# A change to a kernel

A Trainium2 kernel in raw Bass. Each change is traced through the code before it is run; then its result is given, and at the end why.

## The inputs

From the reference program:

~~~python
kernel_name = 'mk_vit_tower_cls_d1_tok_img768_r4_0d3323'
~~~

The reference program's inputs, by name, type and shape:

~~~text
x: float32 [16, 128, 128, 3]
cls_tok: float32 [1, 1, 192]
L0_tok_W: float32 [768, 192]
L0_tok_b: float32 [192]
L0_attn_w_qkv: float32 [192, 768]
L0_attn_temp: float32 [12, 1]
L0_attn_w_out: float32 [768, 192]
L0_attn_b_out: float32 [192]
L0_ffn_ln1_g: float32 [192]
L0_ffn_ln1_b: float32 [192]
L0_ffn_W1: float32 [768, 192]
L0_ffn_b1: float32 [768]
L0_ffn_ln2_g: float32 [768]
L0_ffn_ln2_b: float32 [768]
L0_ffn_W2: float32 [192, 768]
L0_ffn_b2: float32 [192]
L0_ffn_sparsity: float32 []
~~~

## The kernel

This version passes the check below. Parts that the changes do not touch are left out, as marked.

~~~python
from contextlib import ExitStack
import numpy as np
import concourse.bass as bass
from concourse import mybir
from concourse.alu_op_type import AluOpType as ALU
ACT = mybir.ActivationFunctionType
AX = mybir.AxisListType
F32 = mybir.dt.float32
BF16 = mybir.dt.bfloat16
I32 = mybir.dt.int32
F16 = mybir.dt.float16
U16 = mybir.dt.uint16
P = 128
# ... lines 14 to 16 left out
D = 192
HALF = D // 2
HID = 768
C = HID // P
HEADS = 12
IPT = P // PATCHES
TILES = BATCH // IPT
EPS = 1e-5
N_W = HID * D
WCOLS = N_W // P
HI_ROUNDS = 15
LO_ROUNDS = 16
ROUNDS = HI_ROUNDS + LO_ROUNDS
FOLD = SEQ // 2
BIG = 3.0e38
ROUND_MAGIC = 1.5 * 2.0 ** 23
# ... lines 33 to 41 stand in the diff
def head_row(h):
    c = h // 2
    return 32 * (c % 4) + 2 * (c // 4) + h % 2
def vit_block(nc, x_t, cls_tok, tok_w, rows3, w_qkv, temp_cols, w_out, ln1_gb, w1_flat, w1_t, b1,
              ln2_gb, w2_t, sparsity, head_cols, rows_ident, out):
    ctx = ExitStack()
    with ctx:
        def sb(name, shape, dt=F32):
            return ctx.enter_context(nc.sbuf_tensor(name, shape, dt))
        def pb(name, shape, dt=F32):
            return ctx.enter_context(nc.psum_tensor(name, shape, dt))
        def sem(name):
            return ctx.enter_context(nc.semaphore(name))
        x_sb = sb("x_sb", [P, TILES, C, P])
        tokw_sb = sb("tokw_sb", [P, C, D])
        rows3_sb = sb("rows3_sb", [P, 3, D])
        tokb_sb, bout_sb, b2_sb = (rows3_sb[:, i, :] for i in range(3))
        wqkv_sb = sb("wqkv_sb", [HALF, 2, HID])
        wout_sb = sb("wout_sb", [P, C, D])
# ... lines 61 to 68 left out
        ones = sb("ones", [P, P])
# ... lines 70 to 73 left out
        h0 = sb("h0", [P, TILES, D])
        h0c = sb("h0c", [BATCH, D])
        hn = sb("hn", [P, 2, D])
# ... lines 77 to 99 left out
        h1 = sb("h1", [P, TILES, D])
        h1c = sb("h1c", [BATCH, D])
        yn = sb("yn", [P, 2, D])
        ync = sb("ync", [BATCH, D])
# ... lines 104 to 107 left out
        w1q = sb("w1q", [HALF + 1, 2, HID])
        w1t_sb = sb("w1t_sb", [HALF, 2, HID])
# ... lines 110 to 117 stand in the diff
        crow = sb("crow", [P, D])
        gl = sb("gl", [P, 2, C, P + BATCH])
# ... lines 120 to 123 left out
        fin = sb("fin", [P, 2, D])
        w1f_sb = sb("w1f_sb", [P, WCOLS])
        w2f_sb = sb("w2f_sb", [P, C, D])
        w2f = w2f_sb[:, :, :].rearrange("p c n -> p (c n)")
        flat = [w1f_sb[:, :], w2f]
        absw = sb("absw", [P, 2, WCOLS])
        hi16 = sb("hi16", [P, 2, WCOLS], U16)
        lo16 = sb("lo16", [P, 2, WCOLS], U16)
        wide = sb("wide", [P, 2, WCOLS])
        cmask = sb("cmask", [P, 2, WCOLS], BF16)
        asum = sb("asum", [P, 2])
        part = sb("part", [P, 4], F16)
        signs = sb("signs", [P, WCOLS - ONES_COLS], BF16)
        cand_off = sb("cand_off", [P, 2])
        cand = sb("cand", [P, 2])
        turn = sb("turn", [P, 2])
        stepc = sb("stepc", [P, 1])
# ... lines 141 to 146 stand in the diff
        ps_w = pb("ps_w", [P, 2, 512])
        ps_b = pb("ps_b", [P, 2, 512])
        ps_l = pb("ps_l", [P, 512])
        ps_o = pb("ps_o", [P, 512])
        ps_t = pb("ps_t", [P, 512])
# ... lines 152 to 157 stand in the diff
        row_in = sem("row_in")
        flat_in = [sem("w1_flat_in"), sem("w2_flat_in")]
        q_in = sem("q_in")
        wqkv_in = sem("wqkv_in")
        attn_in = sem("attn_in")
        ffn_in = sem("ffn_in")
        memsets = sem("memsets")
        ones_set = sem("ones_set")
        tok_done = sem("tok_done")
        h0_ready = sem("h0_ready")
# ... lines 168 to 216 left out
        abs_done = sem("abs_done")
        halves_ready = sem("halves_ready")
        q_step = sem("q_step")
        cand_ready = sem("cand_ready")
        mask_ready = sem("mask_ready")
        part_done = sem("part_done")
        part_copied = sem("part_copied")
# ... lines 224 to 237 stand in the diff
        rows_done = sem("rows_done")
        rows_ready = sem("rows_ready")
        N_ATTN = 3
        N_FFN = 4
        CLS = TILES
# ... lines 243 to 250 stand in the diff
            return t, CLS_WITH if t == CLS else t, col, n, h1c[:] if t == CLS else h1[:, t, :]
        def last_job(t):
# ... lines 253 to 255 left out
        def stores_before(i, j):
            return sum(1 if t == CLS else IPT for t, _, _ in JOBS[i:j:2])
        @block.sync
        def _(sp):
            sp.dma_start(x_sb[:, 0], x_t[0]).then_inc(x_in[0], 16)
            sp.dma_start(flat[0], w1_flat).then_inc(flat_in[0], 16)
            sp.dma_start(h0c[:], cls_tok.partition_broadcast(BATCH)).then_inc(row_in, 16)
            sp.dma_start(rows3_sb[:], rows3.partition_broadcast(P)).then_inc(row_in, 16)
# ... lines 264 to 268 left out
            sp.dma_start(w1t_sb[:], w1_t).then_inc(ffn_in, 16)
            sp.dma_start(w1q[HALF:HALF + 1, 1, :], b1).then_inc(ffn_in, 16)
            sp.dma_start(ln1gb_sb[:], ln1_gb).then_inc(ffn_in, 16)
            sp.dma_start(ln2gb_sb[:], ln2_gb).then_inc(ffn_in, 16)
            for i, (t, _, n) in enumerate(JOBS):
# ... lines 274 to 280 left out
            for i in range(2):
                sp.wait_ge(stored[i], 16 * stores_before(i, NJ))
# ... lines 283 to 289 stand in the diff
            return ps_w if j % 2 == 0 else ps_b
        def contract_bank(j):
            return ps_t if j % 2 == 0 else ps_o
# ... lines 293 to 295 left out
        def _(pe):
            def count(r, both=False):
                pe.wait_ge(mask_ready, r + 1)
                for m in range(2):
                    chunks = MCH if both or m == 0 else ONES_CH
                    for k in range(chunks):
                        last = nc.tensor.matmul(cnt_part[:, m:m + 1], cmask[:, m, k * P:(k + 1) * P],
                                                twos_bf[:, 0:1], start=(k == 0), stop=(k == chunks - 1))
                last.then_inc(part_done, 1)
            def total(r, both=False):
                pe.wait_ge(part_copied, r + 1)
                if not both:
                    nc.tensor.matmul(cnt_all, ones_bf[:], half_n[:], start=True, stop=False)
                    nc.tensor.matmul(cnt_all, ones_bf[:], part[:, 0:2], start=False, stop=False)
                    last = nc.tensor.matmul(cnt_all, ones_bf[:], part[:, 2:4], start=False, stop=True)
                else:
                    last = nc.tensor.matmul(cnt_all, ones_bf[:], part[:, 0:4:3], start=True, stop=True)
                last.then_inc(count_done, 1)
            def embed(t, ks):
# ... lines 315 to 322 stand in the diff
                    last = nc.tensor.matmul(dst, x_sb[:, t, k, :], tokw_sb[:, k, :],
                                            start=(k == 0), stop=(k == C - 1))
                if ks[-1] == C - 1:
                    last.then_inc(tok_done, 1)
# ... lines 327 to 335 left out
            def project(t, cs):
                if cs[0] == 0:
                    pe.wait_ge(hT_ready, t + 2)
                    if t == 0:
                        pe.wait_ge(wqkv_in, 16)
                    else:
                        pe.wait_ge(w_copied, t)
                n = P + 1 if t == 0 else P
                at = t * P + (t > 0)
                for c in cs:
                    for k in range(2):
                        last = nc.tensor.matmul(ps_w[:, c // 3, (c % 3) * n:(c % 3 + 1) * n],
                                                wqkv_sb[:, k, c * P:(c + 1) * P], hT_all[:, k, at:at + n],
                                                start=(k == 0), stop=(k == 1))
                if cs[-1] == C - 1:
# ... lines 351 to 357 stand in the diff
                        j = 2 * (c % 3) + b
                        g = 32 * (c % 4)
                        last = nc.tensor.matmul(ps_l[g:g + 32, b * SEQ:(b + 1) * SEQ],
# ... lines 361 to 363 left out
            def spread(t, cs):
                if cs[0] == 0:
                    pe.wait_ge(pi_ready, t + 1)
                    if t == 0:
                        pe.wait_ge(h0_ready, TILES)
# ... lines 369 to 371 left out
                for c in cs:
                    last = nc.tensor.matmul(ps_b[:, c // 3, (c % 3) * 2 * (SEQ + 1):(c % 3 + 1) * 2 * (SEQ + 1)],
# ... lines 374 to 377 left out
            def combine(t, cs):
# ... lines 379 to 384 left out
                for c in cs:
                    last = nc.tensor.matmul(ps_o[:, 0:D], oT[:, t % 2, c, :], wout_sb[:, c, :],
# ... lines 387 to 389 left out
            def combine_cls():
                pe.wait_ge(ocls_ready, TILES)
                pe.wait_ge(h1_ready, TILES)
                for c in range(C):
                    last = nc.tensor.matmul(ps_o[0:BATCH, 0:D], ocls[:, c, :], wout_sb[:, c, :],
                                            start=(c == 0), stop=(c == C - 1))
                last.then_inc(out_done, 1)
            def beta_row():
                pe.wait_ge(tern_step, 4)
                pe.wait_ge(bet_ready, 1)
                for c in range(C):
                    nc.tensor.matmul(ps_t[:, 0:D], bet_b[:, c, :], w2q[:, c, :], start=(c == 0), stop=(c == C - 1))
            def column_sums():
                pe.wait_ge(w2g_ready, C)
                for c in range(C):
                    last = nc.tensor.matmul(ps_t[:, D:2 * D], ones[:], w2g[:, c, 0:D],
# ... lines 406 to 425 left out
            def hidden(t):
                n = width(t)
                pe.wait_ge(yT_ready, 2 * (t + 1))
                if t == 0:
                    pe.wait_ge(tern_step, 2)
# ... lines 431 to 441 left out
            def contract(i):
# ... lines 443 to 451 left out
                for c in range(C):
                    nc.tensor.matmul(dst[0:n, 0:D + 1], gl[:, ht % 2, c, at:at + n], w2g[:, c, :],
                                     start=(c == 0), stop=(c == C - 1))
                pe.wait_ge(gsum_ready, ht + 1)
                nc.tensor.matmul(dst[0:n, D + 1:D + 2], gsum[:, ht % 2, at:at + n], ones[:, 0:1],
                                 start=True, stop=True).then_inc(ffn_done, 1)
            pe.wait_ge(ones_set, 4)
# ... lines 459 to 507 stand in the diff
                if s >= 2:
                    combine(s - 2, range(2, 3))
# ... lines 510 to 527 stand in the diff
            combine(TILES - 2, range(C))
            turn_yn(1)
# ... lines 530 to 537 left out
            for t in range(1, TILES):
# ... lines 539 to 542 left out
                    contract(last_job(t) - 1)
                if t + 2 < TILES:
# ... lines 545 to 552 stand in the diff
            act.dma_start(hcols_sb[:], head_cols).then_inc(attn_in, 16)
            def signs_of(r):
                act.wait_ge(cand_ready, cands(r))
                if r == 0:
                    act.wait_ge(halves_ready, 2)
                keys = hi16 if r < HI_ROUNDS else lo16
                with nc.allow_low_precision(reason="whole numbers up to WCOLS are exact in float16"):
                    nc.scalar.activation(signs[:], keys[:, 1, ONES_COLS:], ACT.Sign, bias=cand[:, 1:2], scale=-1.0,
                                         accum_out=part[:, 1:2])
# ... lines 562 to 595 left out
            def exps(t):
                act.wait_ge(nmx_ready, t + 1)
                for b in range(IPT):
                    nc.scalar.activation(ex[:, b, :], ps_l[:, b * SEQ:(b + 1) * SEQ], ACT.Exp, bias=nmx[:, b:b + 1],
                                         accum_out=sm[:, b:b + 1]).then_inc(exp_done, 1)
            def scale_pi(t):
# ... lines 602 to 604 left out
                for b in range(IPT):
                    nc.scalar.activation(pi[:, b, 0:SEQ], ex[:, b, :], ACT.Copy, scale=rsm[:, b:b + 1],
                                         accum_out=sp[:, 0, b:b + 1]).then_inc(pi_scaled, 1)
# ... lines 608 to 619 left out
            def gamma_w2():
                act.wait_ge(gb_ready, 2)
                act.wait_ge(tern_step, 4)
                for c in range(C):
                    nc.scalar.activation(w2g[:, c, 0:D], w2q[:, c, :], ACT.Copy, scale=gb2_s[:, 0, c:c + 1])\
                        .then_inc(w2g_ready, 1)
            for r in range(EARLY):
                signs_of(r)
                copy_part(r)
            for t in range(TILES):
                r = EARLY + t
# ... lines 631 to 633 left out
                if t == PROJECT_0 + 1:
                    act.wait_ge(w_done, 1)
                    nc.scalar.copy(wcls[:], ps_w[:, :, 0:3 * (P + 1)].rearrange("p k (c n) -> p k c n", n=P + 1)
                                   [:, :, :, P]).then_inc(wcls_copied, 1)
# ... lines 638 to 671 stand in the diff
            gamma_w2()
            for t in range(1, TILES):
                gelu(t)
        @block.gpsimd
        def _(pool):
            def rstd_front(f):
# ... lines 678 to 682 left out
                nc.gpsimd.tensor_scalar(rs0[0:n, i, 0:1], mv0[0:n, i, 1:2], EPS, None, ALU.add).then_inc(rs0_step, 1)
# ... lines 684 to 686 left out
            def add_bias(f):
                pool.wait_ge(hn_ready, f + 1)
                if f == 0:
                    nc.gpsimd.tensor_tensor(h0c[:], h0c[:], bout_sb[0:BATCH, :], ALU.add).then_inc(bias_in_h0, 1)
                else:
                    nc.gpsimd.tensor_tensor(h0[:, f - 1, :], h0[:, f - 1, :], bout_sb, ALU.add)\
                        .then_inc(bias_in_h0, 1)
            def spread_cls():
                pool.wait_ge(wcls_copied, 1)
                for i in range(2):
                    for b in range(IPT):
# ... lines 698 to 700 left out
                        nc.gpsimd.tensor_tensor(
                            wsq[:, i, :, :, PATCHES].rearrange("p k (c b) -> p k c b", b=IPT)[:, :, :, b],
                            wcls[:], wcls[:], ALU.mult).then_inc(wcls_spread, 1)
            def dots(t):
# ... lines 705 to 707 left out
                nc.gpsimd.tensor_tensor(wwp[:], w_s[:, t % 2], wp[:, t % 2], ALU.mult).then_inc(wwp_ready, 1)
                pool.wait_ge(wwp_ready, t + 1)
                nc.gpsimd.tensor_tensor(wwp[:, :, :, 0:FOLD], wwp[:, :, :, 0:FOLD], wwp[:, :, :, SEQ - FOLD:SEQ],
                                        ALU.add).then_inc(wwp_folded, 1)
            def plus_one(t):
                pool.wait_ge(ds_ready, t + 1)
                pool.wait_ge(inv_sum_ready, t + 1)
                nc.gpsimd.tensor_tensor(att[:, 0, :], ds[:], inv_sum[:], ALU.mult).then_inc(att_step, 1)
                pool.wait_ge(att_step, 2 * t + 1)
                nc.gpsimd.tensor_scalar(att[:, 1, :], att[:, 0, :], -1.0, -1.0, ALU.mult, ALU.add)\
                    .then_inc(att_step, 1)
            def attend(t):
# ... lines 720 to 724 left out
                nc.gpsimd.tensor_tensor(dst, src[:, :, 0:PATCHES],
                                        att[:, 2, :].unsqueeze(2).to_broadcast([P, 12, PATCHES]), ALU.mult)\
                    .then_inc(oT_ready, 1)
                nc.gpsimd.tensor_tensor(ocls[:, :, IPT * t:IPT * (t + 1)],
                                        src[:, :, PATCHES].rearrange("p (c b) -> p c b", b=IPT),
                                        att[:, 2, :].rearrange("p (c b) -> p c b", b=IPT), ALU.mult)\
                    .then_inc(ocls_ready, 1)
            def rstd_mid(t):
                n = BATCH if t == CLS else P
                pool.wait_ge(st1_step, 2 * t + 2)
                nc.gpsimd.tensor_scalar(rs1[0:n, t, 0:1], mv1[0:n, t, 1:2], 1.0 + EPS, EPS * EPS, ALU.mult, ALU.add)\
# ... lines 736 to 739 left out
            def moments(i):
# ... lines 741 to 745 left out
                nc.gpsimd.tensor_tensor(ms[0:n, b, 0:1], mom[0:n, b, 0:1], mom[0:n, b, 0:1], ALU.mult)\
                    .then_inc(ms_step, 1)
                pool.wait_ge(ms_step, 5 * i + 1)
                nc.gpsimd.tensor_tensor(ms[0:n, b, 1:2], mom[0:n, b, 1:2], ms[0:n, b, 0:1], ALU.subtract)\
                    .then_inc(ms_step, 1)
                pool.wait_ge(ms_step, 5 * i + 2)
                nc.gpsimd.tensor_scalar(ms[0:n, b, 0:1], ms[0:n, b, 1:2], 0.0, EPS, ALU.max, ALU.add)\
# ... lines 753 to 757 left out
                nc.gpsimd.tensor_tensor(ms[0:n, b, 3:4], mom[0:n, b, 0:1], ms[0:n, b, 2:3], ALU.mult)\
                    .then_inc(ms_step, 1)
            def add_crow(i):
# ... lines 761 to 766 left out
                nc.gpsimd.tensor_tensor(h, h, crow[0:n, :], ALU.add).then_inc(crow_in_h1, 1)
            nc.gpsimd.memset(neg_half[:], -0.5).then_inc(memsets, 1)
            nc.gpsimd.memset(w2g[:, :, D:D + 1], 1.0).then_inc(memsets, 1)
            pool.wait_ge(memsets, 3)
            pool.wait_ge(row_in, 32)
            rstd_front(0)
            add_bias(0)
# ... lines 774 to 779 stand in the diff
                if t >= 2:
                    rstd_mid(t - 2)
                dots(t)
                if t == LAST_ROUNDS:
# ... lines 784 to 795 left out
        def _(dve):
            nc.vector.memset(ones[:], 1.0).then_inc(ones_set, 1)
# ... lines 798 to 800 left out
            nc.vector.memset(half_n[:, 1:2], float(WCOLS - ONES_COLS)).then_inc(ones_set, 1)
# ... lines 802 to 805 left out
            nc.vector.memset(cand_off[:, 1:2], 0.0)
            def first_cands(rounds):
# ... lines 808 to 813 stand in the diff
                nc.vector.tensor_scalar(hi16[:, m, :], v[:, :, 1], 0x7FFF, None, ALU.bitwise_and)\
                    .then_inc(halves_ready, 1)
            def masks(r):
                dve.wait_ge(cand_ready, cands(r))
                keys = hi16 if r < HI_ROUNDS else lo16
                if r == 0:
                    dve.wait_ge(halves_ready, 2)
                nc.vector.tensor_scalar(cmask[:, 0, :], keys[:, 0, :], cand[:, 0:1], None, ALU.is_lt)
                nc.vector.tensor_scalar(cmask[:, 1, 0:ONES_COLS], keys[:, 1, 0:ONES_COLS], cand[:, 1:2], None,
                                        ALU.is_lt).then_inc(mask_ready, 1)
            def turn_of(r):
                dve.wait_ge(count_done, r + 1)
                nc.vector.tensor_scalar(turn[:], cnt_all, col(8), 0.5, ALU.is_le, ALU.subtract)\
                    .then_inc(turn_step, 1)
            def next_cand(r):
                dve.wait_ge(turn_step, r + 1)
                dve.wait_ge(step_halved, r + 1)
                nc.vector.scalar_tensor_tensor(cand[:], turn[:], stepc[:], cand[:], ALU.mult, ALU.add)\
                    .then_inc(cand_ready, 1)
            def halve(r):
                if r != HI_ROUNDS - 1:
                    nc.vector.tensor_scalar(stepc[:], stepc[:], 0.5, None, ALU.mult).then_inc(step_halved, 1)
# ... lines 836 to 854 stand in the diff
                if r == HI_ROUNDS - 1:
                    low_keys()
# ... lines 857 to 883 stand in the diff
                    dve.wait_ge(h0_ready, f)
                nc.vector.bn_stats(st0[0:n, f % 2, :], h0c[:] if f == 0 else h0[:, f - 1, :]).then_inc(st0_step, 1)
# ... lines 886 to 889 left out
            def take_tok(t):
                dve.wait_ge(tok_done, t + 1)
                src = embed_bank(t)[:, 0:D]
                nc.vector.tensor_tensor(h0[:, t, :], src, tokb_sb, ALU.add).then_inc(h0_ready, 1)
            def norm_front(f):
                n = BATCH if f == 0 else P
                i = f % 2
                src = h0c[:] if f == 0 else h0[:, f - 1, :]
                dve.wait_ge(rs0_step, 2 * f + 2)
                if f >= 2:
                    dve.wait_ge(hn_turned, f - 1)
                nc.vector.tensor_scalar(hn[0:n, i, :], src, mv0[0:n, i, 0:1], rs0[0:n, i, 1:2],
                                        ALU.subtract, ALU.mult).then_inc(hn_ready, 1)
            def temp_cols_in():
                dve.wait_ge(attn_in, 16 * N_ATTN)
                nc.vector.tensor_tensor(tcols[:], hcols_sb[:], temp_sb[:], ALU.mult).then_inc(tcols_ready, 1)
            def norms(t):
                dve.wait_ge(wsq_ready, t + 1)
                if t == 0:
                    dve.wait_ge(wcls_spread, 4 * IPT)
                nc.vector.tensor_reduce(n2[:], wsq[:, t % 2].rearrange("p k j n -> p (k j) n"), AX.X, ALU.add)\
                    .then_inc(norm_step, 1)
            def guard_norms(t):
                dve.wait_ge(norm_step, 3 * t + 1)
                nc.vector.tensor_scalar(inv[:, 0, :], n2[:], 1e-24, None, ALU.max).then_inc(norm_step, 1)
            def invert_norms(t):
                dve.wait_ge(norm_step, 3 * t + 2)
                nc.vector.reciprocal(inv[:, 1, :], inv[:, 0, :]).then_inc(norm_step, 1)
            def place_norms(t):
                dve.wait_ge(norm_step, 3 * t + 3)
                if t == 0:
                    dve.wait_ge(tcols_ready, 1)
                if t >= 1:
                    dve.wait_ge(logits_done, t)
                nc.vector.tensor_tensor(invm[:, :, :].rearrange("p (c b) h -> p c b h", b=IPT),
                                        tcols[:, :, :].unsqueeze(2).to_broadcast([P, C, IPT, 32]),
                                        inv[:, 1, :].rearrange("p (c b) -> p c b", b=IPT).unsqueeze(3)
                                        .to_broadcast([P, C, IPT, 32]), ALU.mult).then_inc(invm_ready, 1)
            def row_max(t):
                dve.wait_ge(logits_done, t + 1)
                nc.vector.tensor_reduce(nmx[:], ps_l[:, 0:IPT * SEQ].rearrange("p (b n) -> p b n", n=SEQ),
# ... lines 931 to 934 left out
            def sum_guard(t):
                dve.wait_ge(pi_scaled, 2 * (t + 1))
                nc.vector.tensor_scalar(sp[:, 1, :], sp[:, 0, :], 1e-8, None, ALU.add).then_inc(sp_ready, 1)
# ... lines 938 to 940 left out
            def spread_view():
                return ps_b[:, :, 0:6 * (SEQ + 1)].rearrange("p k (j n) -> p k j n", n=SEQ + 1)
            def weigh(t):
# ... lines 944 to 947 left out
                nc.vector.tensor_tensor(wp[:, t % 2], w_s[:, t % 2], spread_view()[:, :, :, 0:SEQ], ALU.mult)\
# ... lines 949 to 953 left out
            def sum_dots(t):
# ... lines 955 to 957 left out
                nc.vector.tensor_reduce(ds[:], wwp[:, :, :, 0:SEQ - FOLD].rearrange("p k j n -> p (k j) n"),
                                        AX.X, ALU.add).then_inc(ds_ready, 1)
# ... lines 960 to 964 left out
            def take_out(t):
# ... lines 966 to 969 left out
                nc.vector.tensor_tensor(h1[:, t, :] if t < TILES else h1c[:], ps_o[0:n, 0:D], src, ALU.add)\
# ... lines 971 to 981 left out
            def sel_op(ins):
                done[0] += 1
                ins.then_inc(sel_step2, 1)
                dve.wait_ge(sel_step2, done[0])
            def lower_statistic():
                dve.wait_ge(cand_ready, ROUNDS + 2)
                sel_op(nc.vector.tensor_tensor(bits[:, 0, :], cand[:], cand_off[:], ALU.subtract))
                sel_op(nc.vector.tensor_copy(bits[:, 1, :], hi_f[:]))
                sel_op(nc.vector.tensor_scalar(bits[:, 2, :], bits[:, 1, :], 16, None, ALU.logical_shift_left))
                sel_op(nc.vector.tensor_tensor(bits[:, 3, :], bits[:, 2, :], bits[:, 0, :], ALU.bitwise_or))
                dve.wait_ge(abs_done, 2)
                for m in range(2):
                    last = nc.vector.tensor_scalar(cmask[:, m, :], absw[:, m, :], s_lo[:, m:m + 1], None, ALU.is_le)
                last.then_inc(mask_ready, 1)
            def next_statistic():
                for m in range(2):
                    sel_op(nc.vector.tensor_scalar(wide[:, m, :], absw[:, m, :], s_lo[:, m:m + 1], BIG,
                                                   ALU.is_le, ALU.mult))
                for m in range(2):
                    nc.vector.tensor_tensor_reduce(out=wide[:, m, :], in0=wide[:, m, :], in1=absw[:, m, :],
                                                   scale=1.0, scalar=BIG, op0=ALU.add, op1=ALU.min,
                                                   accum_out=sel[:, 0, m:m + 1]).then_inc(sel_step2, 1)
                    done[0] += 1
                dve.wait_ge(sel_step2, done[0])
                nc.vector.tensor_scalar(sel[:, 1, :], sel[:, 0, :], -1.0, None, ALU.mult).then_inc(next_ready, 1)
            def thresholds():
                dve.wait_ge(count_done, ROUNDS + 1)
                sel_op(nc.vector.tensor_scalar(sel[:, 5, :], cnt_all, 0.5, None, ALU.mult))
                nc.vector.tensor_scalar(sel[:, 3, :], sel[:, 5, :], col(5), None, ALU.is_gt).then_inc(sel_step, 1)
                dve.wait_ge(sel_step, 1)
                sel_op(nc.vector.tensor_tensor(sel[:, 4, :], sel[:, 3, :], s_lo, ALU.mult))
                sel_op(nc.vector.tensor_scalar(sel[:, 5, :], sel[:, 3, :], 1.0, None, ALU.subtract))
                dve.wait_ge(next_all, 1)
                sel_op(nc.vector.tensor_tensor(sel[:, 6, :], sel[:, 5, :], sel[:, 2, :], ALU.mult))
                sel_op(nc.vector.tensor_tensor(sel[:, 7, :], sel[:, 4, :], sel[:, 6, :], ALU.add))
                sel_op(nc.vector.tensor_scalar(sel[:, 8, :], s_lo, col(6), None, ALU.mult))
# ... lines 1018 to 1025 stand in the diff
                return sel[0:n, 11, m:m + 1]
            def ternary_1():
                dve.wait_ge(ffn_in, 16 * N_FFN)
                nc.vector.tensor_scalar(w1neg[:], w1t_sb[:], below(0, HALF), None, ALU.is_lt).then_inc(tern_step, 1)
                dve.wait_ge(tern_step, 1)
# ... lines 1031 to 1041 stand in the diff
            def spread_beta():
                dve.wait_ge(gb_ready, 2)
                nc.vector.tensor_copy(bet_b[:], gb2_s[:, 1, :].unsqueeze(2).to_broadcast([P, C, P]))\
                    .then_inc(bet_ready, 1)
            def common_rows():
                dve.wait_ge(rows_done, 1)
                nc.vector.tensor_tensor(crow[:], ps_t[:, 0:D], b2_sb, ALU.add).then_inc(rows_ready, 1)
                nc.vector.tensor_scalar(cg[:], ps_t[:, D:2 * D], -1.0, None, ALU.mult).then_inc(rows_ready, 1)
            def norm_mid(t):
# ... lines 1051 to 1054 left out
                nc.vector.tensor_scalar(dst, src, mv1[0:n, t, 0:1], rs1[0:n, t, 1:2], ALU.subtract, ALU.mult)\
                    .then_inc(ync_ready if t == CLS else yn_ready, 1)
            def take_yT(t):
# ... lines 1058 to 1061 left out
                for k in range(2):
                    nc.vector.tensor_scalar(yT[0:HALF, t % 2, k, 0:n],
                                            ffn_turn_bank(t)[0:HALF, 128 + k * n:128 + (k + 1) * n],
                                            gb1_s[:, 0, k:k + 1], gb1_s[:, 1, k:k + 1], ALU.mult, ALU.add)\
                        .then_inc(yT_ready, 1)
            def sum_squares(t):
# ... lines 1068 to 1071 left out
                nc.vector.tensor_reduce(gsum[:, t % 2, 0:n], glsq[:, t % 2, :, 0:n].rearrange("p c n -> p n c"),
                                        AX.X, ALU.add).then_inc(gsum_ready, 1)
            def take_moments(i):
# ... lines 1075 to 1078 left out
                nc.vector.tensor_scalar(mom[0:n, i % 2, :], contract_bank(i)[0:n, D:D + 2], 1.0 / HID, None, ALU.mult)\
                    .then_inc(mom_ready, 1)
            def finish(i):
# ... lines 1082 to 1087 left out
                nc.vector.scalar_tensor_tensor(fin[0:n, b, :], cg[0:n, :], ms[0:n, b, 3:4], h, ALU.mult, ALU.add)\
                    .then_inc(fin_step, 1)
# ... lines 1090 to 1146 stand in the diff
                    lower_statistic()
                if ahead:
# ... lines 1149 to 1165 stand in the diff
                    stats_mid(s - 2)
                    aggr_mid(s - 2)
# ... lines 1168 to 1180 stand in the diff
            sum_dots(TILES - 1)
            norm_mid(2)
# ... lines 1183 to 1205 left out
def kernel(x, cls_tok, L0_tok_W, L0_tok_b, L0_attn_w_qkv, L0_attn_temp, L0_attn_w_out, L0_attn_b_out, L0_ffn_ln1_g,
# ... lines 1207 to 1221 left out
    ins = {
        "x_t": img.transpose(2, 1, 0, 3),
        "cls_tok": np.asarray(cls_tok).reshape(D),
# ... lines 1225 to 1230 left out
        "w1_flat": np.asarray(L0_ffn_W1).reshape(P, WCOLS),
# ... lines 1232 to 1235 left out
        "sparsity": np.asarray(L0_ffn_sparsity).reshape(1),
# ... lines 1237 to 1241 left out
    for name, a in ins.items():
# ... lines 1243 to 1245 left out
    out = nc.dram_tensor("out_0", (BATCH, SEQ, D), F32, kind="ExternalOutput").ap()
# ... lines 1247 to 1249 left out
~~~

## The check

Each version is built for the chip and then run in the instruction-level simulator with its race detector on. The run must end, and the outputs must be finite and agree with the reference within bounds. A version can fail by a data race, a semaphore race, a deadlock, NaN or inf, wrong values, a read of memory that it has not written, or a refusal by the build. The simulator fills memory that was never written with NaN and refuses most reads of bytes that still belong to an earlier tile.

## Change 1, to the kernel above

~~~diff
--- before.py
+++ after.py
@@ -33,9 +33,9 @@
 MCH = WCOLS // P
 ONES_CH = 4
 ONES_COLS = ONES_CH * P
-EARLY = 1
-ATTN_PLAN = [4, 4, 4, 4, 4, 2]
-assert EARLY + TILES + sum(ATTN_PLAN) == ROUNDS
+EARLY = 2
+ATTN_PLAN = [(0, 1, 2, 3), (0, 2, 3), (0, 1, 2, 3), (0, 1, 2, 3), (0, 1, 2, 3), (0, 1)]
+assert EARLY + TILES + sum(map(len, ATTN_PLAN)) == ROUNDS
 LAST_ROUNDS = len(ATTN_PLAN) - 1
 PROJECT_0 = 3
 CLS_WITH = 3
@@ -110,8 +110,9 @@
         w1neg = sb("w1neg", [HALF, 2, HID])
         gb1_s = sb("gb1_s", [HALF, 2, 2])
         gb2_s = sb("gb2_s", [P, 2, C])
-        w2q = sb("w2q", [P, C, D])
-        w2neg = sb("w2neg", [P, C, D])
+        w2_work = sb("w2_work", [P, 2, WCOLS])
+        hi_value = w2_work[:, :, :]
+        w2q, w2neg = (w2_work[:, i, :].rearrange("p (c n) -> p c n", n=D) for i in range(2))
         w2g = sb("w2g", [P, C, D + 1])
         bet_b = sb("bet_b", [P, C, P])
         cg = sb("cg", [P, D])
@@ -141,6 +142,7 @@
         q_sb = sb("q_sb", [P, 1])
         qs = sb("qs", [P, 12])
         hi_f = sb("hi_f", [P, 2])
+        hi_top = sb("hi_top", [P, 2])
         bits = sb("bits", [P, 4, 2], I32)
         sel = sb("sel", [P, 12, 2])
         w_scale = sb("w_scale", [P, 2])
@@ -152,6 +154,7 @@
         ps_c = pb("ps_c", [P, 512])
         cnt_part = ps_c[:, 0:2]
         cnt_all = ps_c[:, 4:6]
+        asum_all = ps_c[:, 8:10]
         x_in = [sem(f"x_in{t}") for t in range(TILES)]
         tokw_in = sem("tokw_in")
         consts_in = sem("consts_in")
@@ -224,14 +227,15 @@
         count_done = sem("count_done")
         turn_step = sem("turn_step")
         step_halved = sem("step_halved")
+        hi_value_ready = sem("hi_value_ready")
         low_step = sem("low_step")
         sel_step = sem("sel_step")
         sel_step2 = sem("sel_step2")
         next_ready = sem("next_ready")
         next_all = sem("next_all")
-        asum_done = sem("asum_done")
         thresh_ready = sem("thresh_ready")
         tern_step = sem("tern_step")
+        scale_ready = sem("scale_ready")
         gb_ready = sem("gb_ready")
         w2g_ready = sem("w2g_ready")
         bet_ready = sem("bet_ready")
@@ -243,8 +247,9 @@
         JOBS = [(t, 0, P) for t in range(TILES)]
         JOBS.insert(CLS_WITH + 1, (CLS, P, BATCH))
         NJ = len(JOBS)
-        rounds_of = {s: [EARLY + TILES + sum(ATTN_PLAN[:s]) + i for i in range(k)]
-                     for s, k in enumerate(ATTN_PLAN)}
+        starts = [EARLY + TILES + sum(map(len, ATTN_PLAN[:i])) for i in range(len(ATTN_PLAN))]
+        rounds_of = {i: {place: starts[i] + k for k, place in enumerate(places)}
+                     for i, places in enumerate(ATTN_PLAN)}
         block = ctx.enter_context(nc.Block())
         def job(i):
             t, col, n = JOBS[i]
@@ -283,7 +288,7 @@
         def turn_bank(f):
             return ps_t if f % 2 == 0 else ps_b[:, 0, :]
         def embed_bank(t):
-            return ps_o if t % 2 == 0 else ps_b[:, 1, :]
+            return (ps_o, ps_b[:, 1, :], ps_l)[t % 3]
         def ffn_turn_bank(j):
             return ps_c if j % 2 == 0 else ps_l
         def hidden_bank(j):
@@ -315,8 +320,8 @@
                 if ks[0] == 0:
                     if t == 0:
                         pe.wait_ge(tokw_in, 16)
-                    if t >= 2:
-                        pe.wait_ge(h0_ready, t - 1)
+                    if t >= 3:
+                        pe.wait_ge(h0_ready, t - 2)
                     pe.wait_ge(x_in[t], 16)
                 dst = embed_bank(t)[:, 0:D]
                 for k in ks:
@@ -351,7 +356,9 @@
                     last.then_inc(w_done, 1)
             def logits(t):
                 pe.wait_ge(invm_ready, t + 1)
-                if t >= 1:
+                if t == 0:
+                    pe.wait_ge(h0_ready, TILES - 2)
+                else:
                     pe.wait_ge(exp_done, 2 * t)
                 for b in range(IPT):
                     for c in range(C):
@@ -459,49 +466,45 @@
             embed(0, range(C))
             for r in range(EARLY):
                 count(r)
-                embed(1, range(0, 3))
+                embed(1, range(3 * r, 3 * r + 3))
                 total(r)
             pe.wait_ge(consts_in, 16)
             for t in range(TILES):
-                r = EARLY + t
-                if t + 1 < TILES:
-                    embed(t + 1, range(3 if t == 0 else 0, 4))
-                if t == PROJECT_0:
-                    project(0, range(0, 3))
-                count(r)
+                if t + 2 < TILES:
+                    embed(t + 2, range(C))
+                if t == PROJECT_0 or t == TILES - 2:
+                    project(0 if t == PROJECT_0 else 1, range(0, 3))
+                count(EARLY + t)
                 turn_hn(t)
-                if t + 1 < TILES:
-                    embed(t + 1, range(4, C))
                 if t == PROJECT_0:
                     project(0, range(3, C))
-                total(r)
-                if t == TILES - 1:
+                total(EARLY + t)
+                if t == TILES - 2:
                     logits(0)
             turn_hn(TILES)
             for s in range(TILES):
-                rr = rounds_of.get(s, [])
+                rr = rounds_of.get(s, {})
                 ahead = s + 1 < TILES
-                if ahead:
+                if 1 <= s < TILES - 1:
                     project(s + 1, range(0, 3))
-                if s == LAST_ROUNDS + 1:
-                    pe.wait_ge(abs_done, 2)
-                    pe.wait_ge(sel_step, 1)
-                    nc.tensor.matmul(cnt_all, ones[:], asum[:], start=True, stop=True).then_inc(asum_done, 1)
-                if len(rr) > 0:
+                if 0 in rr:
                     count(rr[0])
                 if ahead:
                     project(s + 1, range(3, 4))
-                if len(rr) > 0:
+                if s == 1:
+                    pe.wait_ge(abs_done, 2)
+                    nc.tensor.matmul(asum_all, ones[:], asum[:], start=True, stop=True)
+                if 0 in rr:
                     total(rr[0])
                 if ahead:
                     project(s + 1, range(4, C))
                 if s >= 2:
                     combine(s - 2, range(0, 1))
-                if len(rr) > 1:
+                if 1 in rr:
                     count(rr[1])
                 if s >= 2:
                     combine(s - 2, range(1, 2))
-                if len(rr) > 1:
+                if 1 in rr:
                     total(rr[1])
                 if s == LAST_ROUNDS:
                     count(ROUNDS, both=True)
@@ -510,18 +513,18 @@
                 if s == LAST_ROUNDS:
                     total(ROUNDS, both=True)
                 spread(s, range(0, 4))
-                if len(rr) > 2:
+                if 2 in rr:
                     count(rr[2])
                 spread(s, range(4, C))
-                if len(rr) > 2:
+                if 2 in rr:
                     total(rr[2])
                 if s >= 2:
                     combine(s - 2, range(3, C))
-                if len(rr) > 3:
+                if 3 in rr:
                     count(rr[3])
                 if ahead:
                     logits(s + 1)
-                if len(rr) > 3:
+                if 3 in rr:
                     total(rr[3])
             turn_yn(0)
             hidden(0)
@@ -545,8 +548,8 @@
                     hidden(t + 2)
         @block.scalar
         def _(act):
+            act.dma_start(q_sb[:], sparsity.partition_broadcast(P)).then_inc(q_in, 16)
             act.dma_start(tokw_sb[:], tok_w).then_inc(tokw_in, 16)
-            act.dma_start(q_sb[:], sparsity.partition_broadcast(P)).then_inc(q_in, 16)
             act.dma_start(w2f_sb[:], w2_t).then_inc(flat_in[1], 16)
             act.dma_start(ri_sb[:], rows_ident).then_inc(consts_in, 16)
             act.dma_start(temp_sb[:], temp_cols.partition_broadcast(P)).then_inc(attn_in, 16)
@@ -638,34 +641,34 @@
                     square_w(0)
                 if t == PROJECT_0 + 2:
                     copy_w(0)
+                if t in (2, 3):
+                    m = t - 2
+                    nc.scalar.activation(absw[:, m, :], flat[m], ACT.Abs, accum_out=asum[:, m:m + 1])\
+                        .then_inc(abs_done, 1)
             for s in range(TILES):
-                rr = rounds_of.get(s, [])
+                rr = rounds_of.get(s, {})
                 ahead = s + 1 < TILES
-                if len(rr) > 0:
+                if 0 in rr:
                     signs_of(rr[0])
                 if s == 0:
                     copy_hT(TILES)
                 exps(s)
-                if len(rr) > 0:
+                if 0 in rr:
                     copy_part(rr[0])
                 scale_pi(s)
-                if len(rr) > 1:
+                if 1 in rr:
                     signs_of(rr[1])
                     copy_part(rr[1])
                 if ahead:
                     square_w(s + 1)
                 if s == LAST_ROUNDS:
                     copy_part(ROUNDS)
-                if len(rr) > 2:
+                if 2 in rr:
                     signs_of(rr[2])
                     copy_part(rr[2])
                 if ahead:
                     copy_w(s + 1)
-                if s == 0:
-                    for m in range(2):
-                        nc.scalar.activation(absw[:, m, :], flat[m], ACT.Abs, accum_out=asum[:, m:m + 1])\
-                            .then_inc(abs_done, 1)
-                if len(rr) > 3:
+                if 3 in rr:
                     signs_of(rr[3])
                     copy_part(rr[3])
             gelu(0)
@@ -774,6 +777,10 @@
             for t in range(TILES):
                 rstd_front(t + 1)
                 add_bias(t + 1)
+                if t in (1, 2):
+                    pool.wait_ge(halves_ready, 2)
+                    nc.gpsimd.tensor_scalar(hi_value[:, t - 1, :], hi16[:, t - 1, :], 65536.0, None, ALU.mult)\
+                        .then_inc(hi_value_ready, 1)
                 if t == PROJECT_0 + 1:
                     spread_cls()
             for t in range(TILES):
@@ -808,6 +815,26 @@
                 nc.vector.memset(cand[:, 0:1], 2.0 ** (rounds - 1))
                 nc.vector.memset(cand[:, 1:2], 2.0 ** (rounds - 1) - 0.5).then_inc(cand_ready, 1)
             first_cands(HI_ROUNDS)
+            dve.wait_ge(q_in, 16)
+            steps = [0]
+            def q_op(ins):
+                steps[0] += 1
+                ins.then_inc(q_step, 1)
+                dve.wait_ge(q_step, steps[0])
+            def col(i):
+                return qs[:, i:i + 1]
+            q_op(nc.vector.tensor_scalar(col(0), q_sb[:], float(N_W - 1), None, ALU.mult))
+            q_op(nc.vector.tensor_scalar(col(1), col(0), ROUND_MAGIC, None, ALU.add))
+            q_op(nc.vector.tensor_scalar(col(1), col(1), ROUND_MAGIC, None, ALU.subtract))
+            q_op(nc.vector.tensor_tensor(col(2), col(1), col(0), ALU.is_gt))
+            q_op(nc.vector.tensor_tensor(col(2), col(1), col(2), ALU.subtract))
+            q_op(nc.vector.tensor_scalar(col(4), col(2), 0.0, float(N_W - 1), ALU.max, ALU.min))
+            q_op(nc.vector.tensor_scalar(col(8), col(4), 2.0, None, ALU.mult))
+            q_op(nc.vector.tensor_tensor(col(3), col(0), col(2), ALU.subtract))
+            q_op(nc.vector.tensor_scalar(col(6), col(3), -1.0, 1.0, ALU.mult, ALU.add))
+            q_op(nc.vector.tensor_scalar(col(7), col(3), 0.0, None, ALU.is_gt))
+            q_op(nc.vector.tensor_tensor(col(7), col(2), col(7), ALU.add))
+            q_op(nc.vector.tensor_scalar(col(5), col(7), 0.0, float(N_W - 1), ALU.max, ALU.min))
             for m in range(2):
                 dve.wait_ge(flat_in[m], 16)
                 v = flat[m].bitcast(U16).rearrange("p (n e) -> p n e", e=2)
@@ -836,19 +863,19 @@
             def low_keys():
                 nc.vector.tensor_tensor(hi_f[:], cand[:], cand_off[:], ALU.subtract).then_inc(low_step, 1)
                 dve.wait_ge(low_step, 1)
-                for m in range(2):
-                    nc.vector.tensor_scalar(wide[:, m, :], hi16[:, m, :], hi_f[:, m:m + 1], 65536.0,
-                                            ALU.subtract, ALU.mult).then_inc(low_step, 1)
+                nc.vector.tensor_scalar(hi_top[:], hi_f[:], 65536.0, None, ALU.mult).then_inc(low_step, 1)
+                dve.wait_ge(low_step, 2)
+                dve.wait_ge(hi_value_ready, 2)
                 for m in range(2):
                     v = flat[m].bitcast(U16).rearrange("p (n e) -> p n e", e=2)
-                    dve.wait_ge(low_step, 2 + m)
-                    nc.vector.tensor_tensor(wide[:, m, :], wide[:, m, :], v[:, :, 0], ALU.add).then_inc(low_step, 1)
+                    nc.vector.scalar_tensor_tensor(wide[:, m, :], hi_value[:, m, :], hi_top[:, m:m + 1], v[:, :, 0],
+                                                   ALU.subtract, ALU.add).then_inc(low_step, 1)
                 for m in range(2):
-                    dve.wait_ge(low_step, 4 + m)
+                    dve.wait_ge(low_step, 3 + m)
                     nc.vector.tensor_scalar(lo16[:, m, :], wide[:, m, :], 0.0, 65535.0, ALU.max, ALU.min)\
                         .then_inc(low_step, 1)
                 nc.vector.memset(stepc[:], 2.0 ** (LO_ROUNDS - 1)).then_inc(step_halved, 1)
-                dve.wait_ge(low_step, 7)
+                dve.wait_ge(low_step, 6)
                 first_cands(LO_ROUNDS)
             def next_masks(r):
                 dve.wait_ge(cand_ready, cands(r) + 1)
@@ -857,27 +884,6 @@
                 if r + 1 < ROUNDS:
                     masks(r + 1)
                 halve(r)
-            masks(0)
-            dve.wait_ge(q_in, 16)
-            steps = [0]
-            def q_op(ins):
-                steps[0] += 1
-                ins.then_inc(q_step, 1)
-                dve.wait_ge(q_step, steps[0])
-            def col(i):
-                return qs[:, i:i + 1]
-            q_op(nc.vector.tensor_scalar(col(0), q_sb[:], float(N_W - 1), None, ALU.mult))
-            q_op(nc.vector.tensor_scalar(col(1), col(0), ROUND_MAGIC, None, ALU.add))
-            q_op(nc.vector.tensor_scalar(col(1), col(1), ROUND_MAGIC, None, ALU.subtract))
-            q_op(nc.vector.tensor_tensor(col(2), col(1), col(0), ALU.is_gt))
-            q_op(nc.vector.tensor_tensor(col(2), col(1), col(2), ALU.subtract))
-            q_op(nc.vector.tensor_scalar(col(4), col(2), 0.0, float(N_W - 1), ALU.max, ALU.min))
-            q_op(nc.vector.tensor_scalar(col(8), col(4), 2.0, None, ALU.mult))
-            q_op(nc.vector.tensor_tensor(col(3), col(0), col(2), ALU.subtract))
-            q_op(nc.vector.tensor_scalar(col(6), col(3), -1.0, 1.0, ALU.mult, ALU.add))
-            q_op(nc.vector.tensor_scalar(col(7), col(3), 0.0, None, ALU.is_gt))
-            q_op(nc.vector.tensor_tensor(col(7), col(2), col(7), ALU.add))
-            q_op(nc.vector.tensor_scalar(col(5), col(7), 0.0, float(N_W - 1), ALU.max, ALU.min))
             def stats_front(f):
                 n = BATCH if f == 0 else P
                 if f >= 1:
@@ -1018,8 +1024,6 @@
                 sel_op(nc.vector.tensor_scalar(sel[:, 9, :], sel[:, 7, :], col(3), None, ALU.mult))
                 sel_op(nc.vector.tensor_tensor(sel[:, 10, :], sel[:, 8, :], sel[:, 9, :], ALU.add))
                 sel_op(nc.vector.tensor_scalar(sel[:, 11, :], sel[:, 10, :], -1.0, None, ALU.mult))
-                dve.wait_ge(asum_done, 1)
-                sel_op(nc.vector.tensor_scalar(w_scale[:], cnt_all, 1.0 / N_W, None, ALU.mult))
             def above(m, n=P):
                 return sel[0:n, 10, m:m + 1]
             def below(m, n=P):
@@ -1031,11 +1035,13 @@
                 nc.vector.scalar_tensor_tensor(w1q[0:HALF], w1t_sb[:], above(0, HALF), w1neg[:],
                                                ALU.is_gt, ALU.subtract).then_inc(tern_step, 1)
             def ternary_2():
-                nc.vector.tensor_scalar(w2neg[:], w2f_sb[:], below(1), None, ALU.is_lt).then_inc(tern_step, 1)
+                nc.vector.tensor_scalar(w2neg, w2f_sb[:], below(1), None, ALU.is_lt).then_inc(tern_step, 1)
                 dve.wait_ge(tern_step, 3)
-                nc.vector.scalar_tensor_tensor(w2q[:], w2f_sb[:], above(1), w2neg[:],
+                nc.vector.scalar_tensor_tensor(w2q, w2f_sb[:], above(1), w2neg,
                                                ALU.is_gt, ALU.subtract).then_inc(tern_step, 1)
             def scale_gb():
+                dve.wait_ge(scale_ready, 1)
+                dve.wait_ge(ffn_in, 16 * N_FFN)
                 nc.vector.tensor_scalar(gb1_s[:], ln1gb_sb[:], w_scale[0:HALF, 0:1], None, ALU.mult)\
                     .then_inc(gb_ready, 1)
                 nc.vector.tensor_scalar(gb2_s[:], ln2gb_sb[:], w_scale[:, 1:2], None, ALU.mult).then_inc(gb_ready, 1)
@@ -1090,57 +1096,59 @@
                 dve.wait_ge(fin_step, 2 * i + 1)
                 nc.vector.scalar_tensor_tensor(fin[0:n, b, :], contract_bank(i)[0:n, 0:D], ms[0:n, b, 2:3],
                                                fin[0:n, b, :], ALU.mult, ALU.add).then_inc(fin_step, 1)
+            masks(0)
             dve.wait_ge(row_in, 32)
             stats_front(0)
             aggr_front(0)
             for r in range(EARLY):
                 turn_of(r)
-                norm_front(0)
                 next_cand(r)
                 next_masks(r)
+                if r == 0:
+                    norm_front(0)
             for t in range(TILES):
                 take_tok(t)
+                if t == PROJECT_0 + 3:
+                    norms(0)
                 turn_of(EARLY + t)
                 stats_front(t + 1)
+                if t == PROJECT_0 + 3:
+                    guard_norms(0)
                 next_cand(EARLY + t)
+                if t == PROJECT_0 + 3:
+                    invert_norms(0)
+                    place_norms(0)
                 aggr_front(t + 1)
                 next_masks(EARLY + t)
                 norm_front(t + 1)
                 if t == PROJECT_0 + 1:
                     temp_cols_in()
-                if t == PROJECT_0 + 2:
-                    norms(0)
-                    guard_norms(0)
-                if t == PROJECT_0 + 3:
-                    invert_norms(0)
-                    place_norms(0)
             for s in range(TILES):
-                rr = rounds_of.get(s, [])
-                before = rounds_of.get(s - 1, [])
+                rr = rounds_of.get(s, {})
+                before = rounds_of.get(s - 1, {})
                 ahead = s + 1 < TILES
-                if len(before) > 3:
+                if 3 in before:
                     turn_of(before[3])
                     next_cand(before[3])
                 row_max(s)
-                if len(before) > 3:
+                if 3 in before:
                     next_masks(before[3])
                 soft_scale(s)
-                if s == LAST_ROUNDS + 1:
-                    thresholds()
-                    ternary_1()
-                if len(rr) > 0:
+                if 0 in rr:
                     turn_of(rr[0])
+                if s == 1:
+                    nc.vector.tensor_scalar(w_scale[:], asum_all, 1.0 / N_W, None, ALU.mult).then_inc(scale_ready, 1)
                 sum_guard(s)
-                if len(rr) > 0:
+                if 0 in rr:
                     next_cand(rr[0])
                 invert_sum(s)
-                if len(rr) > 0:
+                if 0 in rr:
                     next_masks(rr[0])
-                if len(rr) > 1:
+                if 1 in rr:
                     turn_of(rr[1])
                 if s >= 1:
                     sum_dots(s - 1)
-                if len(rr) > 1:
+                if 1 in rr:
                     next_cand(rr[1])
                     next_masks(rr[1])
                 if s == LAST_ROUNDS:
@@ -1149,17 +1157,19 @@
                     norms(s + 1)
                 if s >= 1:
                     invert_att(s - 1)
-                if len(rr) > 2:
+                if 2 in rr:
                     turn_of(rr[2])
                 if ahead:
                     guard_norms(s + 1)
-                if len(rr) > 2:
+                if 2 in rr:
                     next_cand(rr[2])
                 if ahead:
                     invert_norms(s + 1)
                     place_norms(s + 1)
-                if len(rr) > 2:
+                if 2 in rr:
                     next_masks(rr[2])
+                if s == LAST_ROUNDS + 1:
+                    thresholds()
                 weigh(s)
                 if s >= 2:
                     take_out(s - 2)
@@ -1168,13 +1178,14 @@
                 if s == LAST_ROUNDS:
                     next_statistic()
                 if s == LAST_ROUNDS + 1:
+                    ternary_1()
                     scale_gb()
-                    ternary_2()
                     norm_mid(0)
-            spread_beta()
             take_yT(0)
             norm_mid(1)
             take_yT(1)
+            ternary_2()
+            spread_beta()
             take_out(TILES - 2)
             stats_mid(TILES - 2)
             aggr_mid(TILES - 2)
~~~

### Trace

1. The hunks, in order.
- Constants: `EARLY` becomes 2, and `ATTN_PLAN` lists places.
- SBUF: `w2q` and `w2neg` become views of `w2_work`, which `hi_value` also views. `hi_top` is new.
- PSUM: `asum_all = ps_c[:, 8:10]`, in the bank of `cnt_part` and `cnt_all`.
- Semaphores: `hi_value_ready` and `scale_ready` are added, `asum_done` is removed.
- `rounds_of` becomes a dict of dicts. `embed_bank` rotates over `ps_o`, `ps_b[:,1]`, `ps_l`.
- PE: new `embed` and `logits(0)` waits on `h0_ready`. Embeds run two tiles ahead. `project(1, 0:3)` and `logits(0)` move to t=6, and the asum matmul to s=1.
- ACT: two DMAs are swapped, and Abs moves to t=2,3.
- Pool: writes `hi_value`.
- DVE: the q block moves up, `low_keys` is rewritten, `masks(0)` moves, `w_scale` is computed at s=1, and the norms, `thresholds` and ternary steps are reordered.

2. Counts. ROUNDS=31. The old assert gives 1+TILES+22=31, so TILES=8. The new one gives 2+8+(4+3+4+4+4+2=21)=31, which holds. `starts` = 10, 14, 17, 21, 25, 29. At s=1 the places are {0:14, 2:15, 3:16}. Round 14 = HI_ROUNDS-1 calls `low_keys`. At s=5 the places are {0:29, 1:30}, then `count(ROUNDS)`. All engines test the same keys, so the rounds stay in order.

3. `low_step`: `hi_f` gives 1, `hi_top` 2, the two `wide` writes 3 and 4, the `lo16` writes 5 and 6. The waits `3 + m` and 6 match. hi16·65536 − hi_f·65536 is exact in fp32, since each term has 15 significant bits, so the value equals the old formula. Pool reads `hi16` after `halves_ready` 2, and DVE reads `hi_value` after `hi_value_ready` 2. `ternary_2` overwrites `w2_work` many self-waits after `low_keys`; its `tern_step` values remain 3 and 4. Both pool operands are in SBUF. WCOLS = 768·192/128 = 1152 = C·D, so the views fit, and SBUF grows by 8 bytes.

4. Embed banks. Tiles 0,3,6 use `ps_o`, tiles 1,4,7 use `ps_b[:,1]`, tiles 2,5 use `ps_l`. `embed(t)` waits `h0_ready >= t-2`, meaning `take_tok(t-3)` has read that bank. `logits(0)` waits `h0_ready >= 6`, which covers `take_tok(5)`, the last `ps_l` reader. `spread(0)` waits `h0_ready` 8. `embed(1)` runs k 0..2, then 3..5, and raises `tok_done` at k=5. These reuses are ordered.

5. Can the moved steps deadlock? At t=6, PE `project(1, 0:3)` needs `hT_ready >= 3` and `w_copied >= 1`, and `copy_w(0)` is at ACT t=5. `logits(0)` follows `total(8)` and needs `invm_ready` 1. DVE t=6 runs `take_tok(6)`, `norms(0)`, `turn_of(8)`, `next_cand(8)`, `place_norms(0)`. None of these waits on `logits(0)`, and `count(9)` comes after it. No cycle appears in the printed lines. The bodies of `copy_w` and `square_w` are left out. Pool `spread_cls` reads the SBUF copy `wcls`, not `ps_w`.

6. The q block. It waits `q_in` 16, and each `q_op` waits on its own `q_step`. `col(8)` is written before `turn_of(0)`. `masks(0)` keeps its waits on `cand_ready` and `halves_ready`. Abs on `flat[m]` follows ACT's `halves_ready` 2 wait in `signs_of(0)`, which follows DVE's `flat_in[m]` waits, so the loads have landed.

7. Is the asum write ordered against readers of `ps_c`? At PE s=1 the order is `count(14)`, `project(2, 3:4)`, `wait abs_done 2`, asum matmul, `total(14)`. `count(14)` raises `part_done`, which releases ACT's `copy_part(14)`. That function turns `cnt_part` into `part` and raises `part_copied`. Its body is left out, but the printed `total` waits `part_copied >= r+1` before touching `ps_c`, and that wait is what has kept PE writes away from ACT's read. The asum matmul is issued before that wait. It waits only on `abs_done`, which was raised at ACT t=3. So a PE write to `ps_c[:, 8:10]` and an ACT read of `ps_c[:, 0:2]` are unordered, on all 128 partitions of one bank. The Trainium skill, "PSUM — Partial Sum Buffer", states that two engines on one bank × quadrant collide even at disjoint columns. The old asum matmul sat at s=6 behind `sel_step` 1, after the last count round, so it had no such neighbour.

8. Does `start=True` on asum corrupt a group? It clears written-bits, not data. `count(14)` has finished its group in PE program order, and `total(14)` opens with `start=True`. Values are unaffected.

9. The `w_scale` read of `asum_all`. At DVE s=1, `turn_of(14)` waits `count_done >= 15`, raised by the last matmul of `total(14)`. The Trainium skill, "TensorE: Matmul & The Clock Gate", says matmuls complete in program order, so the asum result has landed on the chip. The asum matmul itself carries no increment. The next PE write to `ps_c` is `count(15)`, gated by `mask_ready`, which DVE raises later, after self-waits in `low_keys`. `scale_gb` waits `scale_ready`. This read is ordered.

10. `thresholds` at s=6 now runs just before `weigh(6)`, and waits `count_done` 32 and `next_all` 1. The producer of `next_all` is left out. The removed PE wait on `sel_step` guarded a write to `cnt_all` that no longer exists. The next PE writes to `ps_c` come from `turn_yn(0)` via `ffn_turn_bank(0)`. They depend on `norm_mid(0)`, which follows `thresholds` on DVE, whose `sel_op` waits retire the `cnt_all` read. `ternary_2` and `spread_beta` now follow `take_yT(1)`. PE `beta_row` waits `tern_step` 4 and `bet_ready`. DVE reaches both after `take_yT(1)` needs `turn_yn(1)`. The call site of `beta_row` is left out, and lines 528–529 show `turn_yn(1)` right after `hidden(0)` and `combine(6)`. `hidden(0)` needs only `tern_step` 2.

11. Weighing. The semaphore counts, buffer aliasing and bank rotation close in steps 2–6 and 8–10. The open fault is step 7: the asum matmul writes `ps_c` with no wait on `part_copied` 15, while ACT may be reading the round-14 counts from that bank. No semaphore orders the pair, although the columns are disjoint, so the finding depends on bank-level checking. The forecast is a PSUM bank conflict reported as a data race at s=1.

Verdict before the run: it fails with a data race (chance of passing: 42 in 100).

### Result

The version failed with a data race.

~~~text
PsumBankConflict: PSUM bank conflict (core 0): Activation READ(ps_c) and the earlier PE WRITE(ps_c) both use PSUM bank 7, partitions 0-31, and nothing orders them: the earlier instruction is PE instruction #366 and engine Activation is only synchronized with PE instructions through #363.
Prior Instruction I-539 :  PE Matmult wait:S[abs_done]>=2 out=[dt.float32@ps_c_set+8:[[512, 128], [1, 2]]] in=[dt.float32@asum_set:[[2, 128], [1, 2]], dt.float32@ones_set:[[128, 128], [1, 128]]] start_tensor_calc=True stop_tensor_calc=True tile_size=(128, 128) tile_position=(0, 0) 
Current Instruction I-1499 : ACT TensorCopy wait:S[part_done]>=15 out=[dt.float16@part_set:[[4, 128], [3, 2]]] in=[dt.float32@ps_c_set:[[512, 128], [1, 2]]]  update:S[part_copied]++1
~~~

## Trying a fix

Step 7 of the trace found this fault. PE `#366` (I-539) is the asum matmul, waiting only on `abs_done` 2; I-1499 is `copy_part(14)`, released by `part_done` 15. The repair makes the matmul wait for `part_copied` 15 while staying ahead of `total(14)`, whose `count_done` covers it.

~~~diff
--- before.py
+++ after.py
@@ -494,4 +494,5 @@
                 if s == 1:
                     pe.wait_ge(abs_done, 2)
+                    pe.wait_ge(part_copied, rr[0] + 1)
                     nc.tensor.matmul(asum_all, ones[:], asum[:], start=True, stop=True)
                 if 0 in rr:
~~~

At s=1 `rr[0]` is 14, so the matmul waits for `part_copied` 15, the count raised by the conflicting read. `total(14)` already waits for that count, with only the asum matmul between, so no dependency cycle is added. DVE reads the bank after `count_done` 15, and `count(15)` waits for later masks. The remaining risk is a later fault among the moved ternary steps and left-out lines that the early stop hid. Chance of passing: 83 in 100.

The patched version passed the check.

The pass confirms that `part_copied` 15 orders the ACT read before the asum matmul, and that the reordered steps meet the check; the patched version was not run on a chip. The patch cures the fault and keeps the whole change. It gives up the overlap of this matmul with `copy_part(14)`. Inside `total`, for round 14 only, between its own `part_copied` wait and its first matmul, would be an equivalent place (not run).

## Why change 1 failed

The rule comes from the Trainium skill, "PSUM — Partial Sum Buffer": two engines must not access one bank × quadrant at once, even at different columns. On a chip an overlap raises `PSUM_COLLISION` and can corrupt the read counts (not run). In the original kernel this matmul stood at s=6 behind `sel_step` 1, after the last count round.

The trace in hindsight. Step 7 decided it and named the pair that the message reports. It inferred the left-out body of `copy_part`, and the message confirms it. It also settles step 11's doubt: the checker goes by bank and partitions, not by columns. Steps 5 and 10 rested on left-out lines (`copy_w`, `square_w`, the `next_all` producer, the `beta_row` call); the patched version leaves them unchanged and ran to the end in the simulator.

To carry over. When a matmul is given spare columns of a PSUM bank that another engine reads in rounds, check its place between the increment that releases the reader and the wait for the reader's finish. Disjoint columns do not protect it. Either put it behind that wait, or put it before the matmul whose increment releases the reader, provided that earlier readers of the bank have finished; in either case keep it outside any open accumulation group in that bank. In both places a later reader of the bank must be released only after it has completed.
